# A change to a kernel

A Trainium2 kernel in raw Bass. Each change is traced through the code before it is run; then its result is given, and at the end why.

## The inputs

From the reference program:

~~~python
kernel_name = 'mk_vit_tower_cls_d2_tok_img768_r4_ea8677'
~~~

The reference program's inputs, by name, type and shape:

~~~text
x: float32 [32, 3, 96, 96]
cls_tok: float32 [1, 1, 192]
L0_tok_W: float32 [768, 192]
L0_tok_b: float32 [192]
L0_tok_positions: float32 [1, 192, 14, 14]
L0_tok_cls_embedding: float32 [1, 1, 192]
L0_attn_A_w1: float32 [192, 384]
L0_attn_A_b1: float32 [384]
L0_attn_A_w2: float32 [384, 16]
L0_attn_A_b2: float32 [16]
L0_attn_B_w1: float32 [192, 384]
L0_attn_B_b1: float32 [384]
L0_attn_B_w2: float32 [384, 16]
L0_attn_B_b2: float32 [16]
L0_attn_C_w1: float32 [192, 384]
L0_attn_C_b1: float32 [384]
L0_attn_C_w2: float32 [384, 16]
L0_attn_C_b2: float32 [16]
L0_attn_d_w1: float32 [192, 192]
L0_attn_d_b1: float32 [192]
L0_attn_d_w2: float32 [192, 192]
L0_attn_d_b2: float32 [192]
L0_attn_D_param: float32 [192]
L0_attn_log_dt: float32 [192]
L0_ffn_Wr: float32 [8, 192]
L0_ffn_Wi: float32 [8, 768, 192]
L0_ffn_bi: float32 [8, 768]
L0_ffn_Wo: float32 [8, 192, 768]
L0_ffn_bo: float32 [8, 192]
L1_attn_down_W: float32 [192, 96]
L1_attn_down_b: float32 [96]
L1_attn_up_W: float32 [96, 192]
L1_attn_up_b: float32 [192]
L1_attn_f_in_W: float32 [96, 384]
L1_attn_f_conv_w: float32 [192, 4]
L1_attn_f_conv_b: float32 [192]
L1_attn_f_xproj_W: float32 [192, 56]
L1_attn_f_dt_W: float32 [24, 192]
L1_attn_f_dt_b: float32 [192]
L1_attn_f_A_log: float32 [192, 16]
L1_attn_f_D: float32 [192]
L1_attn_f_out_W: float32 [192, 96]
L1_attn_f_ln_g: float32 [96]
L1_attn_f_ln_b: float32 [96]
L1_attn_b_in_W: float32 [96, 384]
L1_attn_b_conv_w: float32 [192, 4]
L1_attn_b_conv_b: float32 [192]
L1_attn_b_xproj_W: float32 [192, 56]
L1_attn_b_dt_W: float32 [24, 192]
L1_attn_b_dt_b: float32 [192]
L1_attn_b_A_log: float32 [192, 16]
L1_attn_b_D: float32 [192]
L1_attn_b_out_W: float32 [192, 96]
L1_attn_b_ln_g: float32 [96]
L1_attn_b_ln_b: float32 [96]
L1_ffn_router_w: float32 [8, 192]
L1_ffn_router_b: float32 [8]
L1_ffn_expert_w: float32 [8, 192, 192]
L1_ffn_expert_b: float32 [8, 192]
~~~

## The kernel

This version passes the check below. Parts that the changes do not touch are left out, as marked.

~~~python
import numpy as np
import concourse.bass as bass
from concourse import mybir
from contextlib import ExitStack
BATCH, SEQ, D = 32, 38, 192
GROUPS = 4
IMG = BATCH // GROUPS
T = IMG * SEQ
HALF = T // 2
GRID = 6
NP = GRID * GRID
KP, PDIM = 6, 128
DM, DR = 128, 64
PK = T + HALF
NSEQ = PK // SEQ
NS = 16
NC = 2
STEPS = NS // NC
FB = 128 // NS
QB = 2
MAIN_BLOCKS, FEAT_BLOCKS = DM // FB, D // FB
# ... lines 22 to 27 stand in the diff
BN, RANK = 96, 24
TILES, TW = 3, 102
STARTS = (0, 101, 202)
# ... lines 31 to 33 left out
PAIRS = GROUPS * TILES * TW * 2
CAP_BLOCKS = -(-GROUPS * TILES * TW // 128)
# ... lines 36 to 40 left out
def _layout(widths):
    at, out = 0, {}
# ... lines 43 to 46 left out
PAD = DM + DR + 2 * DR
# ... lines 48 to 53 left out
W128 = [
    ("ident", 128), ("gsum", 128 + MAIN_BLOCKS - 1), ("gsumr", 128 + DR + REST_BLOCKS - 1), ("d_w2", PAD), ("rank", EXPERTS),
    ("r_w", EXPERTS), ("eoff", EXPERTS), ("blk", CAP_BLOCKS), ("below", EXPERTS * EXPERTS), ("bid", BLOCKS), ("tri", TW),
    ("down", BN), ("down_b", 1), ("up", D), ("up_b", 2),
]
for _d in "fb":
# ... lines 60 to 70 stand in the diff
SEG64 = [0, ATR["r_w"][0], ATR["down"][0], C64]
class Signal:
    def __init__(self, sem, per_group, start=0):
        self.sem, self.per_group, self.start = sem, per_group, start
    def after(self, g, k):
        return g * self.per_group + (self.start + k)
def later(signal):
    return Signal(signal.sem, signal.per_group, GROUPS * signal.per_group)
class Stage:
    pass
def vit_tower(nc, x_p, c128a, c64a, c128, c64, sel_d, ex_m, ex_r, ex_b, out_m, out_r):
    fp32, bf16, i32, u32 = mybir.dt.float32, mybir.dt.bfloat16, mybir.dt.int32, mybir.dt.uint32
    ALU, ACT, AX = mybir.AluOpType, mybir.ActivationFunctionType, mybir.AxisListType
    with ExitStack() as ctx:
        def sb(name, shape, dt=fp32):
            return ctx.enter_context(nc.sbuf_tensor(name, shape, dt))
        def sem(name):
            return ctx.enter_context(nc.semaphore(name))
        def sig(name, per_group):
            return Signal(sem(name), per_group)
# ... lines 91 to 102 left out
        WX = sb("WX", [128, 3, FFN + FT * D + FT])
# ... lines 104 to 109 left out
        def cm(name, a=0, b=None, p=128, p0=0):
            buf, (at, width) = (CMA, ATA[name]) if name in ATA else (CM, AT[name])
            return buf[p0:p, at + a:at + (width if b is None else b)]
        def cr(name, a=0, b=None):
            buf, (at, width) = (CRA, ATRA[name]) if name in ATRA else (CR, ATR[name])
            return buf[:, at + a:at + (width if b is None else b)]
# ... lines 116 to 119 left out
        P, M, Q = Stage(), Stage(), Stage()
# ... lines 121 to 134 left out
        def gate_buffers(s, name):
            s.LWK = sb(name + "_LW", [128, T])
            s.LW = s.LWK[0:EXPERTS, :]
# ... lines 138 to 145 stand in the diff
            s.DL = sb(name + "_DL", [128, PK])
            s.UP = sb(name + "_UP", [128, PK])
# ... lines 148 to 152 left out
        norm_buffers(P, "p")
        norm_buffers(Q, "q")
# ... lines 155 to 160 stand in the diff
        xp = sb("xp", [128, KP, IMG * NP])
        HID = sb("HID", [128, 10, T])
        HIDrK = sb("HIDr", [128, T])
        HIDr = HIDrK[0:DR, :]
        HB = sb("HB", [BN, T])
        ZS = sb("ZS", [128, PK])
        YS = sb("YS", [BN, 2, T])
        Om = sb("Om", [128, T])
        Or = sb("Or", [DR, T])
        dAK, BBK = (sb(x, [128, SLOTS * QB * T]) for x in ("dA", "BB"))
# ... lines 171 to 209 left out
        L.Cm, L.Cr, L.VE, L.RS, L.SQm, L.SQr, L.Xm, L.Xr = P.Cm, P.Cr, P.VE, P.RS, P.SQm, P.SQr, M.Xm, M.Xr
        L.Hm, L.Hr, L.HrK, L.XrK, L.SQrK = P.Hm, P.Hr, P.HrK, M.XrK, P.SQrK
        HBm, HBr = HID[:, 0, :], HID[0:DR, 1, :]
        PS = ctx.enter_context(nc.psum_tensor("PS", [128, 8, 512], fp32))
        B_BANK, C_BANK, A_BANK = 0, 2, 5
        Y_BANK = 3
        HIDDEN_BANKS = (4, 4, 4, 4, 7, 4, 4, 7, 4, 4, 7)
        HIDDEN_BEFORE = (None, 0, 1, 2, None, 3, 5, 4, 6, 8, None)
# ... lines 218 to 223 stand in the diff
        keep_d = nc.dram_tensor("keep_d", [GROUPS, TW, TILES * (2 * EXPERTS + 4)], fp32, kind="Internal").ap()
        s_const = [sem(f"s_const{i}") for i in range(3)]
# ... lines 226 to 232 left out
        out_rows = [sem(f"out_rows{i}") for i in range(3)]
        h_loaded, keep_loaded, gathered = sig("h_loaded", 32), sig("keep_loaded", 16), sig("gathered", 16 * 2 * TILES)
# ... lines 235 to 241 stand in the diff
            s.ln_log, s.ln_rstd, s.ln_x = sig(n + "_ln_log", count), sig(n + "_ln_rstd", count), sig(n + "_ln_x", count)
# ... lines 243 to 249 stand in the diff
            s.scanned, s.prod_ready, s.summed = (sig(n + x, count * STEPS) for x in ("_scanned", "_prod_ready", "_summed"))
            s.w_ready = sig(n + "_w_ready", count)
        norm_signals(P, "p", 1)
        norm_signals(M, "m", 1)
        for s, was in ((L, M), (Q, P)):
            s.ln_mean, s.ln_var, s.ln_centred, s.ln_squares = (later(x) for x in (was.ln_mean, was.ln_var, was.ln_centred, was.ln_squares))
# ... lines 256 to 262 stand in the diff
        landed = [sig(f"landed{i}", 2 * 32 * QSTEPS // SLOTS) for i in range(SLOTS)]
        b_times_w, decay_ready = sig("b_times_w", 2 * QSTEPS), sig("decay_ready", 2 * QSTEPS)
        q_scanned, q_product, q_summed = (sig(x, 2 * QSTEPS) for x in ("q_scanned", "q_product", "q_summed"))
        bc_mm, bc_copied, y_taken = sig("bc_mm", 4), sig("bc_copied", 4), sig("y_taken", 2)
        P.residual, M.residual, Q.residual = sig("p_residual", 1), sig("m_residual", 1), sig("q_residual", 1)
        P.chain, M.chain, Q.chain = sig("p_chain", 6), sig("m_chain", M_CHAIN), sig("q_chain", 19)
# ... lines 269 to 272 left out
        scan_out, y1_added = sig("scan_out", 1), sig("y1_added", STEPS)
# ... lines 274 to 277 left out
        rows_ready, rows_chain, mixed = sig("rows_ready", 1), sig("rows_chain", 3), sig("mixed", TILES)
# ... lines 279 to 281 left out
        abs_ready = sig("abs_ready", 1)
# ... lines 283 to 289 stand in the diff
        dt24_mm, dt24_ready, dt_mm, dt_raw = sig("dt24_mm", 2), sig("dt24_ready", 2), sig("dt_mm", 2), sig("dt_raw", 2)
# ... lines 291 to 345 left out
        def _(sp):
# ... lines 347 to 358 left out
            def first(s, p, m):
# ... lines 360 to 375 left out
            sp.wait_ge(scattered.sem, scattered.after(GROUPS, 0))
            def load_block(i, p):
# ... lines 378 to 385 left out
                sp.dma_start(WX[:, p, :], ex_m[bass.ds(expert, 1), :, :].rearrange("e p n -> p (e n)")).then_inc(s_weights[p], 16)
# ... lines 387 to 395 left out
            sp.wait_ge(h_stored.sem, h_stored.after(GROUPS, 0))
            load_h(0)
            def load_next(g):
                sp.wait_ge(mixed.sem, mixed.after(g, TILES))
# ... lines 400 to 402 left out
            def store(g):
                sp.wait_ge(final.sem, final.after(g, 1))
                sp.dma_start(out_m[bass.ds(g, 1), :, :].rearrange("g p t -> p (g t)"), Om[:, :]).then_inc(stored.sem, 16)
                sp.dma_start(out_r[bass.ds(g, 1), :, :].rearrange("g p t -> p (g t)"), Or[:, :]).then_inc(stored.sem, 16)
            def store_end(g):
                sp.wait_ge(stored.sem, stored.after(g, 32))
                sp.sem_inc(out_free.sem, 1)
            def write_rows(g, k):
                sp.wait_ge(Q.w_ready.sem, Q.w_ready.after(g, k + 1))
                for kind, x in enumerate((DIRS[k].DL, DIRS[k].WV)):
                    sp.dma_start(rows_d[k, kind, 0:DM, :], x[:, 0:T]).then_inc(rows_written.sem, 16)
                    sp.dma_start(rows_d[k, kind, DM:D, 0:HALF], x[0:DR, T:PK]).then_inc(rows_written.sem, 16)
                    sp.dma_start(rows_d[k, kind, DM:D, HALF:T], x[DR:128, T:PK]).then_inc(rows_written.sem, 16)
                sp.wait_ge(rows_written.sem, rows_written.after(g, 96 * (k + 1)))
            def read_rows(g, k, c):
                n, slot = k * QSTEPS + c, c % SLOTS
                if n >= SLOTS or not is_first(g):
                    sp.wait_ge(q_scanned.sem, q_scanned.after(g, n - SLOTS + 1))
                for kind, ring in enumerate((dAq, BBq)):
                    rows, per, j = rows_d[k, kind, 0:DM, :], MAIN_BLOCKS, c * QB
                    if j >= MAIN_BLOCKS:
                        rows, per, j = rows_d[k, kind, DM:D, :], REST_BLOCKS, j - MAIN_BLOCKS
# ... lines 425 to 430 stand in the diff
                for c in range(QSTEPS):
                    read_rows(g, 0, c)
                    if c == 7 and g >= 2:
                        store(g - 2)
                if g >= 2:
                    store_end(g - 2)
# ... lines 437 to 447 stand in the diff
            nc.gpsimd.memset(ones_d[:, :], 1.0 / D)
            nc.gpsimd.memset(ones_bn[:, :], 1.0 / BN)
# ... lines 450 to 472 left out
            def first(s, p, m):
# ... lines 474 to 511 left out
            def product_step(g, k, c):
# ... lines 513 to 518 left out
                nc.gpsimd.tensor_tensor(PRq[:, c % 2], STq[:, c % 2], DIRS[k].Cw.unsqueeze(1).broadcast_to([128, QB, T]),
                                        ALU.mult).then_inc(q_product.sem, 1)
            def part_a(g, tail):
                if g is not None:
                    for c in range(QSTEPS):
                        product_step(g, 0, c)
                        h = HOOKS.get(c)
                        if not is_last(g):
                            if h == 2:
                                pool.wait_ge(rows_ready.sem, rows_ready.after(g + 1, 1))
# ... lines 529 to 538 stand in the diff
            act.dma_start(SELF[:, :], sel_d[:, :]).then_inc(s_sel, 16)
            act.wait_ge(s_const[0], 64)
# ... lines 541 to 544 left out
            nc.scalar.activation(posb_m[:, :], cm("posm"), ACT.Identity, bias=cm("tok_b", 0, 1))
            nc.scalar.activation(posb_r[:, :], cm("posr", p=DR), ACT.Identity, bias=cm("tok_b", 1, 2, p=DR)).then_inc(prep_act, 1)
# ... lines 547 to 554 left out
            def power(s, rows, var, log, rstd, g, k):
                nc.scalar.activation(s.VE[0:rows, :], var, ACT.Ln, bias=eps_col[0:rows, :]).then_inc(log.sem, 1)
                act.wait_ge(log.sem, log.after(g, k))
                nc.scalar.activation(s.RS[0:rows, :], s.VE[0:rows, :], ACT.Exp, scale=-0.5).then_inc(rstd.sem, 1)
            def both_rstd(p, m):
                parts = [(s, g, bank) for s, g, bank in ((M, m, 7), (P, p, 4)) if g is not None]
                for s, g, bank in parts:
                    act.wait_ge(s.ln_var.sem, s.ln_var.after(g, 1))
                    nc.scalar.activation(s.VE[:, :], PS[:, bank, 0:T], ACT.Ln, bias=eps_col[:, :]).then_inc(s.ln_log.sem, 1)
# ... lines 564 to 569 left out
            def copy_set(s, g, i, buf, bank, bias):
                act.wait_ge(s.set_mm.sem, s.set_mm.after(g, i + 1))
                kw = {} if bias is None else {"bias": bias}
                nc.scalar.activation(s.V[:, :], PS[:, bank, 0:T], ACT.Identity, **kw).then_inc(s.set_copied.sem, 1)
                nc.scalar.activation(s.S3[:, buf, :], PS[:, bank, 0:T], ACT.Identity, **kw).then_inc(s.set_copied.sem, 1)
            def logits(s, g, bank, bias):
                act.wait_ge(s.logits_mm.sem, s.logits_mm.after(g, 1))
                kw = {} if bias is None else {"bias": bias}
                nc.scalar.activation(s.LW, PS[0:EXPERTS, bank, 0:T], ACT.Identity, **kw).then_inc(s.logits_ready.sem, 1)
# ... lines 579 to 581 left out
            def hidden(g, first, last):
                for j in range(first, last):
                    act.wait_ge(hid_mm.sem, hid_mm.after(g, j + 1))
                    dst, rows = (HID[:, j, :], 128) if j < 10 else (HIDr, DR)
                    nc.scalar.activation(dst, PS[0:rows, HIDDEN_BANKS[j], 0:T], ACT.Silu,
                                         bias=cm("m1_b", j, j + 1, p=rows)).then_inc(hid_ready.sem, 1)
            def in_copies(g, k):
                act.wait_ge(in_mm.sem, in_mm.after(g, k + 1))
                nc.scalar.activation(XS, PS[:, X_BANK, 0:PK], ACT.Copy).then_inc(in_copied.sem, 1)
# ... lines 591 to 597 left out
            def projected(g, k):
                act.wait_ge(dt24_mm.sem, dt24_mm.after(g, k + 1))
                nc.scalar.activation(DT24, PS[0:RANK, Z_BANK[k], 0:T], ACT.Copy).then_inc(dt24_ready.sem, 1)
                act.wait_ge(bc_mm.sem, bc_mm.after(g, 2 * k + 1))
                nc.scalar.activation(DIRS[k].Bw, PS[:, X_BANK, 0:T], ACT.Copy).then_inc(bc_copied.sem, 1)
            def raw_steps(g, k):
                d = "fb"[k]
                act.wait_ge(bc_mm.sem, bc_mm.after(g, 2 * k + 2))
                nc.scalar.activation(DIRS[k].Cw, PS[:, X_BANK, 0:T], ACT.Copy).then_inc(bc_copied.sem, 1)
# ... lines 607 to 610 left out
            def softplus(g, k):
# ... lines 612 to 615 left out
                nc.scalar.activation(LZ, s.OM[:, :], ACT.Ln, bias=1.0).then_inc(log_dt_ready.sem, 1)
# ... lines 617 to 639 left out
            def output(g, k):
                act.wait_ge(out_mm.sem, out_mm.after(g, k + 1))
                nc.scalar.activation(DIRS[k].YT, PS[0:BN, AFTER_BANK[k], 0:T], ACT.Copy).then_inc(out_copied.sem, 1)
            def output_rstd(g, k):
                act.wait_ge(bn_centred.sem, bn_centred.after(g, k + 1))
                nc.scalar.activation(Q.SQm[0:BN, :], Q.Cm[0:BN, :], ACT.Square).then_inc(bn_squares.sem, 1)
                act.wait_ge(bn_var.sem, bn_var.after(g, k + 1))
                power(Q, BN, PS[0:BN, AFTER_BANK[k], 0:T], bn_log, bn_rstd, g, k + 1)
            def first(s, p, m):
                if s is not None:
                    p_decay(s, 0)
                for c in range(STEPS):
# ... lines 652 to 667 left out
                    if c == 4:
                        if p is not None:
                            hidden(p, 2, 4)
                        if m is not None:
# ... lines 672 to 674 left out
                            nc.scalar.activation(XTOK[0:TW, 0:2, :], PS[0:TW, 4, 0:2 * D].rearrange("p (t n) -> p t n", n=D), ACT.Copy).then_inc(xtok_copied.sem, 1)
                    if c == 5:
                        if m is not None:
                            act.wait_ge(xtok_mm.sem, xtok_mm.after(m, 2))
                            nc.scalar.activation(XTOK[0:TW, 2, :], PS[0:TW, 4, 0:D], ACT.Copy).then_inc(xtok_copied.sem, 1)
# ... lines 680 to 684 left out
                    if c == 7 and p is not None:
                        act.wait_ge(P.set_mm.sem, P.set_mm.after(p, 1))
                        nc.scalar.activation(P.V[:, :], PS[:, 7, 0:T], ACT.Identity, bias=cm("m2_b", 0, 1)).then_inc(P.set_copied.sem, 1)
                        hidden(p, 9, 11)
                if p is not None:
                    if s is not None:
                        act.wait_ge(P.c_bc.sem, P.c_bc.after(s, STEPS))
                    act.wait_ge(abs_ready.sem, abs_ready.after(p, 1))
                    nc.scalar.activation(P.S3[:, 0, :], P.V[:, :], ACT.Copy).then_inc(P.set_copied.sem, 1)
# ... lines 694 to 697 left out
                    nc.scalar.activation(P.UP[DR:128, T:PK], P.Xr[:, HALF:T], ACT.Copy).then_inc(packed_x.sem, 1)
                    act.wait_ge(delta_mm.sem, delta_mm.after(p, 1))
                    if s is not None:
                        act.wait_ge(ap_ready.sem, ap_ready.after(s, STEPS))
                    nc.scalar.activation(P.DL[:, 0:T], PS[:, 7, 0:T], ACT.Sigmoid, bias=cm("d_b2", 0, 1))
                    nc.scalar.activation(P.DL[:, T:PK], PS[:, 7, T:PK], ACT.Sigmoid, bias=cm("d_b2", 1, 2)).then_inc(delta_ready.sem, 1)
            first_pass(act, first)
            def gelus(i, p):
# ... lines 706 to 708 left out
                for h in range(2):
                    act.wait_ge(wide_mm.sem, wide_mm.after(b, h + 1))
                    for j in range(HALF_FT):
                        f = h * HALF_FT + j
                        last = nc.scalar.activation(HX[:, p, f, :], PS[:, WIDE_BANK + 2 * p + h, j * 128:(j + 1) * 128], ACT.Gelu,
                                                    bias=WX[:, p, FFN + FT * D + f:FFN + FT * D + f + 1])
                    last.then_inc(gelu_ready.sem, 1)
            over_blocks(act, gelus)
            def part_a(g, tail):
                for n in range(QSTEPS):
# ... lines 719 to 725 left out
                    if tail is not None:
# ... lines 727 to 730 left out
                        if c == 4:
                            squares(Q, tail, 0)
# ... lines 733 to 738 stand in the diff
                            nc.scalar.activation(Q.gate[0:TW, 7], Q.gate[0:TW, 6], ACT.Exp).then_inc(shift_exp.sem, 1)
                    if g is not None:
# ... lines 741 to 748 left out
            def part_b(g, tail, nxt):
                for n in range(QSTEPS):
# ... lines 751 to 755 left out
                    if g is not None:
                        if c == 0:
# ... lines 758 to 762 left out
                            nc.scalar.activation(HBr, L.Hr[:, :], ACT.Copy).then_inc(hb_copied.sem, 1)
                        if c == 1:
                            output_rstd(g, 0)
                    if nxt is not None:
# ... lines 767 to 769 left out
                        if c == 3:
                            act.wait_ge(bott_mm.sem, bott_mm.after(nxt, 1))
                            nc.scalar.activation(HB[:, :], PS[0:BN, 5, 0:T], ACT.Identity, bias=cm("down_b", p=BN)).then_inc(bott_ready.sem, 1)
# ... lines 773 to 781 left out
            second_pass(act, part_a, part_b)
        @block.vector
# ... lines 784 to 790 stand in the diff
            nc.vector.memset(ones_row[0:1, :], 1.0).then_inc(blank, 1)
# ... lines 792 to 803 left out
            def centre(s, src, g, li, bank):
                dve.wait_ge(s.ln_mean.sem, s.ln_mean.after(g, li + 1))
                nc.vector.tensor_tensor(s.Cm[:, :], src.Hm[:, :], PS[:, bank, 0:T], ALU.subtract).then_inc(s.ln_centred.sem, 1)
                nc.vector.tensor_tensor(s.Cr[:, :], src.Hr[:, :], PS[0:DR, bank, 0:T], ALU.subtract).then_inc(s.ln_centred.sem, 1)
            def scale(s, g, li):
                dve.wait_ge(s.ln_rstd.sem, s.ln_rstd.after(g, li + 1))
                nc.vector.tensor_tensor(s.Xm[:, :], s.Cm[:, :], s.RS[:, :], ALU.mult)
                nc.vector.tensor_tensor(s.Xr[:, :], s.Cr[:, :], s.RS[0:DR, :], ALU.mult).then_inc(s.ln_x.sem, 1)
# ... lines 812 to 826 left out
            def gates_top(s, g, bank):
# ... lines 828 to 843 left out
                if s is Q:
                    nc.vector.tensor_tensor(s.gate[0:TW, 6], L, over(m1), ALU.subtract).then_inc(shift_ready.sem, 1)
            def gates_weights(s, g):
# ... lines 847 to 856 left out
                nc.vector.tensor_tensor(w, oh1, oh2, ALU.add).then_inc(s.gates_ready.sem, 1)
# ... lines 858 to 864 left out
            def give_slots(g):
# ... lines 866 to 868 left out
                link(M, g, nc.vector.tensor_tensor(pos, PS[0:TW, 7, 0:TILES * EXPERTS].rearrange("p (t e) -> p t e", e=EXPERTS),
                                                   run[:, :].unsqueeze(1).broadcast_to([TW, TILES, EXPERTS]), ALU.add))
                nc.vector.tensor_tensor(run[:, :], run[:, :], PS[0:TW, 7, TILES * EXPERTS:(TILES + 1) * EXPERTS], ALU.add)
# ... lines 872 to 875 left out
                nc.vector.tensor_copy(slot_u[:, :, :], KEEP[:, :, 2 * EXPERTS + 2:2 * EXPERTS + 4]).then_inc(slots_ready.sem, 1)
# ... lines 877 to 887 stand in the diff
            def scan_step(g, c):
                dve.wait_ge(P.b_bc.sem, P.b_bc.after(g, c + 1))
                nc.vector.tensor_tensor(BB[:, c % 2], P.WV[:, :].unsqueeze(1).broadcast_to([128, NC, PK]),
# ... lines 891 to 911 left out
            def direction_step(g, k, c):
                n, slot, back = k * QSTEPS + c, c % SLOTS, k == 1
# ... lines 914 to 921 left out
                nc.vector.tensor_tensor_scan(flat(STq[:, c % 2], back), flat(dAq[:, slot], back),
                                             flat(BBq[:, slot], back), 0.0, ALU.mult, ALU.add).then_inc(q_scanned.sem, 1)
            def tokens(g):
                for k in range(2):
                    Hs, rows, pos, cls, bank = ((P.Hm, 128, posb_m, "cls_m", 7), (P.Hr, DR, posb_r, "cls_r", 4))[k]
# ... lines 927 to 946 left out
            def first_scan_output(g, before):
# ... lines 948 to 950 left out
                dve.wait_ge(y1_added.sem, y1_added.after(g, STEPS))
# ... lines 952 to 981 left out
            def steps(g, k):
# ... lines 983 to 991 left out
                first = slice(SEQ - 1, SEQ) if k == 1 else slice(0, 1)
                nc.vector.memset(seqs(s.DL[:, :])[:, :, first], RESTART).then_inc(Q.w_ready.sem, 1)
            def gated_output(g, k):
                d, s = "fb"[k], DIRS[k]
                dve.wait_ge(q_summed.sem, q_summed.after(g, (k + 1) * QSTEPS))
# ... lines 997 to 1003 left out
            def output_centre(g, k):
                dve.wait_ge(out_copied.sem, out_copied.after(g, k + 1))
                dve.wait_ge(bn_mean.sem, bn_mean.after(g, k + 1))
                nc.vector.tensor_tensor(Q.Cm[0:BN, :], DIRS[k].YT, PS[0:BN, AFTER_BANK[k], 0:T], ALU.subtract).then_inc(bn_centred.sem, 1)
# ... lines 1008 to 1014 left out
            def first(s, p, m):
# ... lines 1016 to 1063 left out
            used, blocks, start, delta, end, last_b = (counts[:, j, :] for j in range(6))
            which, expert, before, place, place2 = (block_f[:, j, :] for j in range(5))
            dve.wait_ge(slots_ready.sem, slots_ready.after(GROUPS, 0))
# ... lines 1067 to 1125 left out
            def combine(g):
                dve.wait_ge(gathered.sem, gathered.after(g, 16 * 2 * TILES))
                for t in range(TILES):
                    last = nc.vector.tensor_scalar(M.ACC[0:TW, t, :], GA[:, t, 0, :], KEEP[:, t, 2 * EXPERTS:2 * EXPERTS + 1], None, ALU.mult)
                last.then_inc(M.acc_started.sem, 1)
                dve.wait_ge(M.acc_started.sem, M.acc_started.after(g, 1))
# ... lines 1132 to 1147 stand in the diff
                dve.wait_ge(final.sem, final.after(g, 1))
            def part_a(g, tail):
                for n in range(QSTEPS):
# ... lines 1151 to 1191 left out
            def part_b(g, tail, nxt):
                for n in range(QSTEPS):
# ... lines 1194 to 1196 left out
                    if n == 0:
                        if tail is not None:
# ... lines 1199 to 1208 stand in the diff
                        if c == 1:
                            dve.wait_ge(M.back_T.sem, M.back_T.after(nxt, 1))
# ... lines 1211 to 1228 left out
                    if g is not None:
                        if c == 1:
# ... lines 1231 to 1238 stand in the diff
        @block.tensor
        def _(pe):
            pe.wait_ge(prep_pool, 1)
            pe.wait_ge(blank, BLANKS + 1)
            pe.wait_ge(sel_ready, 2)
            def mm(out, lhsT, rhs, first, last):
                return nc.tensor.matmul(out, lhsT, rhs, start=first, stop=last)
            def both(out, s, wm, wr):
                mm(out, wm, s.Xm[:, :], True, False)
                return mm(out, wr, s.XrK[:, :], False, True)
            def mean(s, src, g, li, bank):
                mm(PS[:, bank, 0:T], ones_d[:, :], src.Hm[:, :], True, False)
                mm(PS[:, bank, 0:T], ones_d[:, :], src.HrK[:, :], False, True).then_inc(s.ln_mean.sem, 1)
            def variance(s, g, li, bank):
                pe.wait_ge(s.ln_squares.sem, s.ln_squares.after(g, 2 * li + 2))
                mm(PS[:, bank, 0:T], ones_d[:, :], s.SQm, True, False)
                mm(PS[:, bank, 0:T], ones_d[:, :], s.SQrK[:, :], False, True).then_inc(s.ln_var.sem, 1)
# ... lines 1256 to 1281 left out
            def logits(s, g, bank, wm, wr):
                pe.wait_ge(s.ln_x.sem, s.ln_x.after(g, s.ln_x.per_group))
                both(PS[:, bank, 0:T], s, wm, wr).then_inc(s.logits_mm.sem, 1)
            def logits_T(s, g, bank):
                pe.wait_ge(s.logits_ready.sem, s.logits_ready.after(g, 1))
                for t, a in enumerate(STARTS):
                    last = mm(PS[0:TW, bank, t * EXPERTS:(t + 1) * EXPERTS], s.LWK[:, a:a + TW],
                              cm("ident", 0, EXPERTS), True, True)
                last.then_inc(s.logits_T.sem, 1)
            def gates_T(s, g, bank):
                pe.wait_ge(s.gates_ready.sem, s.gates_ready.after(g, 1))
                for t, a in enumerate(STARTS):
# ... lines 1294 to 1305 stand in the diff
                    at = t * D + DM
                    last = nc.tensor.transpose(PS[:, bank_r, a:a + TW], s.ACCK[0:TW, at:at + 128], cm("ident", 0, TW, p=TW))
                last.then_inc(s.back_T.sem, 1)
            def project_half(k, z):
                return packed(PS[:, (X_BANK, Z_BANK[k])[z], :], ("fin", "bin")[k] + ("_x", "_z")[z], HB, BN)
# ... lines 1311 to 1331 left out
            def direction_out(g, k):
                pe.wait_ge(y_gated.sem, y_gated.after(g, k + 1))
                contract(PS[0:BN, AFTER_BANK[k], 0:T], "fb"[k] + "out", DIRS[k].CV[:, 0:T], DIRS[k].GRrK, BN).then_inc(out_mm.sem, 1)
                pe.wait_ge(out_copied.sem, out_copied.after(g, k + 1))
                mm(PS[0:BN, AFTER_BANK[k], 0:T], ones_bn[:, :], DIRS[k].YT, True, True).then_inc(bn_mean.sem, 1)
            def direction_var(g, k):
                pe.wait_ge(bn_squares.sem, bn_squares.after(g, k + 1))
                mm(PS[0:BN, AFTER_BANK[k], 0:T], ones_bn[:, :], Q.SQm[0:BN, :], True, True).then_inc(bn_var.sem, 1)
            def sum_step(g, k, c):
# ... lines 1341 to 1344 left out
                for i in range(QB):
                    j, x = c * QB + i, PRq[:, c % 2, i, :]
                    if j < MAIN_BLOCKS:
                        at = MAIN_BLOCKS - 1 - j
                        last = mm(PS[:, Y_BANK, 0:T], cm("gsum", at, at + 128), x, j == 0, j == MAIN_BLOCKS - 1)
                    else:
                        at = FEAT_BLOCKS - 1 - j
# ... lines 1352 to 1354 left out
            def token_rows(g, tiles):
                for t in tiles:
                    a, col = STARTS[t], t % 2 * D
# ... lines 1358 to 1373 left out
            def first(s, p, m):
# ... lines 1375 to 1492 left out
            def narrow(i, p):
# ... lines 1494 to 1499 left out
                for f in range(FT):
                    w = FFN + f * D
                    last = mm(out, HX[:, p, f, :], WX[:, p, w:w + D], False, f == FT - 1)
# ... lines 1503 to 1509 left out
                    narrow(*previous(i, p))
# ... lines 1511 to 1528 stand in the diff
                    project_half(1, 0)
# ... lines 1530 to 1533 left out
                if tail is not None:
                    sum_step(tail, 1, QSTEPS - 1)
                for n in range(QSTEPS):
# ... lines 1537 to 1548 left out
                    if tail is not None:
                        if c == 1:
                            direction_var(tail, 1)
                        if c == 2:
                            pe.wait_ge(y_sum.sem, y_sum.after(tail, 1))
                            mm(PS[:, 5, 0:T], cm("up", 0, DM, p=BN), YS[:, 0, :], True, True)
                            mm(PS[:, 4, 0:T], cm("up", DM, DM + 128, p=BN), YS[:, 0, :], True, True).then_inc(up_proj.sem, 1)
# ... lines 1556 to 1562 left out
                if tail is not None:
                    gates_T(Q, tail, 5)
            def part_b(g, tail, nxt):
                if g is not None:
# ... lines 1567 to 1581 stand in the diff
                        direction_var(g, 0)
# ... lines 1583 to 1589 stand in the diff
                            pe.wait_ge(M.residual.sem, M.residual.after(nxt, 1))
                            mean(L, L, nxt, 0, 5)
                        if c == 2:
                            variance(L, nxt, 0, 5)
                        if c == 3:
                            pe.wait_ge(L.ln_x.sem, L.ln_x.after(nxt, 1))
                            both(PS[0:BN, 5, 0:T], L, cm("down"), cr("down")).then_inc(bott_mm.sem, 1)
                            pe.wait_ge(bott_ready.sem, bott_ready.after(nxt, 1))
                            if g is not None:
# ... lines 1599 to 1616 stand in the diff
    return a.reshape(a.shape[0], -1)
def _main_rest(v):
    v = np.asarray(v).reshape(D, -1)
    return np.concatenate([v[0:DM], np.concatenate([v[DM:D], v[DM:D]])], axis=1)
def _main_zero(v):
    v = np.asarray(v)
    out = np.zeros((128, 2, v.shape[1]), np.float32)
    out[:, 0], out[0:DR, 1] = v[0:DM], v[DM:D]
# ... lines 1625 to 1631 left out
def _arrays(inp):
    I = {k: np.asarray(v) for k, v in inp.items()}
# ... lines 1634 to 1637 left out
    def put(name, a):
        a = _rows(a)
        buf, (at, width) = (c128a, ATA[name]) if name in ATA else (c128, AT[name])
        assert a.shape[1] == width, (name, a.shape, width)
        buf[0:a.shape[0], at:at + width] = a
    def put_both(name, w):
        w = _rows(w)
        put(name, w[0:DM])
        buf, (at, width) = (c64a, ATRA[name]) if name in ATRA else (c64, ATR[name])
        buf[:, at:at + width] = w[DM:D]
# ... lines 1648 to 1679 left out
    bias = [_state_columns([I[a + "A_b2"][None], I[a + "B_b2"][None]]), _state_columns([I[a + "C_b2"][None], none[0:1]])]
# ... lines 1681 to 1704 left out
    for d in "fb":
# ... lines 1706 to 1711 left out
        for h, tail in enumerate(("", "_r")):
# ... lines 1713 to 1715 left out
        put(d + "dtw", with_blanks(I[p + "dt_W"]))
        put(d + "dtb", _main_rest(I[p + "dt_b"]))
        put(d + "Alog", np.concatenate([a.reshape(FB, -1, NS).transpose(2, 0, 1).reshape(128, -1) for a in (I[p + "A_log"][0:DM], I[p + "A_log"][DM:D])], axis=1))
        put(d + "Dp", _main_rest(I[p + "D"]))
        ow = _main_zero(I[p + "out_W"])
        put(d + "out", ow[:, 0])
        put(d + "out_r", ow[:, 1])
# ... lines 1723 to 1729 stand in the diff
    return {"x_p": x_p, "c128a": c128a, "c64a": c64a, "c128": c128, "c64": c64, "sel_d": sel, "ex_m": ex_m, "ex_r": ex_r, "ex_b": ex_b}
def kernel(**inputs):
# ... lines 1732 to 1735 left out
    args = [nc.dram_tensor(n, a.shape, mybir.dt.from_np(a.dtype), kind="ExternalInput").ap() for n, a in arrays.items()]
    out_m = nc.dram_tensor("out_m", (GROUPS, DM, T), mybir.dt.float32, kind="ExternalOutput").ap()
    out_r = nc.dram_tensor("out_r", (GROUPS, DR, T), mybir.dt.float32, kind="ExternalOutput").ap()
# ... lines 1739 to 1742 left out
~~~

## The check

Each version is built for the chip and then run in the instruction-level simulator with its race detector on. The run must end, and the outputs must be finite and agree with the reference within bounds. A version can fail by a data race, a semaphore race, a deadlock, NaN or inf, wrong values, a read of memory that it has not written, or a refusal by the build. The simulator fills memory that was never written with NaN and refuses most reads of bytes that still belong to an earlier tile.

## Change 1, to the kernel above

~~~diff
--- before.py
+++ after.py
@@ -22,6 +22,7 @@
 REST_BLOCKS = FEAT_BLOCKS - MAIN_BLOCKS
 QSTEPS = FEAT_BLOCKS // QB
 SLOTS, AHEAD = 4, 2
+MIX_PARTS, MIX_FROM = 6, 4
 HOOKS = {0: 0, 1: 1, 2: 2, 3: 3, 5: 4, 6: 5, 7: 6, 8: 7}
 EXPERTS, FFN = 8, 768
 FT = FFN // 128
@@ -60,11 +61,11 @@
     W128 += [(_d + "in_x", PAD), (_d + "in_z", PAD), (_d + "cw", 8), (_d + "cb", 2), (_d + "xdt", RANK), (_d + "xb", NBLK), (_d + "xc", NBLK),
              (_d + "xdt_r", RANK), (_d + "xb_r", NBLK), (_d + "xc_r", NBLK), (_d + "dtw", PAD), (_d + "dtb", 2),
              (_d + "Dp", 2), (_d + "out", BN), (_d + "out_r", BN), (_d + "lng", 2)]
-W128 += [("er_w", EXPERTS), ("er_b", 1), ("ew", EXPERTS * D), ("eb", D)]
+W128 += [("er_w", EXPERTS), ("er_b", 1), ("eb", D), ("ew", EXPERTS * D), ("ewp", EXPERTS // 2 * D), ("end", DR)]
 ATA, C128A = _layout(W128A)
 AT, C128 = _layout(W128)
 W64A = [("m1_w", 1344), ("blank", DR)]
-W64 = [("d_w2", PAD), ("r_w", EXPERTS), ("down", BN), ("er_w", EXPERTS), ("ew", EXPERTS * D)]
+W64 = [("d_w2", PAD), ("r_w", EXPERTS), ("down", BN), ("er_w", EXPERTS), ("end", 128)]
 ATRA, C64A = _layout(W64A)
 ATR, C64 = _layout(W64)
 SEG128 = [0, AT["rank"][0], AT["down"][0], C128]
@@ -138,8 +139,6 @@
             s.gateK = sb(name + "_gate", [128, 12 * TILES * EXPERTS])
             s.gate = s.gateK[:, 0:8 * TILES * EXPERTS].rearrange("p (j t e) -> p j t e", j=8, t=TILES)
             s.gs = sb(name + "_gs", [128, 8, TILES])
-            s.ACCK = sb(name + "_ACC", [128, TILES * D + DR])
-            s.ACC = s.ACCK[:, 0:TILES * D].rearrange("p (t n) -> p t n", t=TILES)
         def scan_buffers(s, name):
             s.V = sb(name + "_V", [NBLK, T])
             s.R = sb(name + "_R", [NBLK, T])
@@ -155,6 +154,9 @@
         M.Cm, M.Cr, M.VE, M.RS, M.SQm, M.SQr, M.SQrK = Q.Cm, Q.Cr, Q.VE, Q.RS, Q.SQm, Q.SQr, Q.SQrK
         gate_buffers(M, "m")
         gate_buffers(Q, "q")
+        M.ACCK = sb("m_ACC", [128, TILES * D + DR])
+        M.ACC = M.ACCK[:, 0:TILES * D].rearrange("p (t n) -> p t n", t=TILES)
+        GX = WX[:, :, :].rearrange("p b n -> p (b n)")[:, 0:(EXPERTS + EXPERTS // 2) * T].rearrange("p (e t) -> p e t", t=T)
         scan_buffers(P, "p")
         scan_buffers(Q, "q")
         P.S3 = sb("p_S3", [NBLK, 2, T], bf16)
@@ -218,6 +220,7 @@
         X_BANK, Z_BANK, AFTER_BANK = 6, (5, 7), (7, 5)
         slots_d = nc.dram_tensor("slots_d", [EXPERTS * CAP_BLOCKS * 128, D], fp32, kind="Internal").ap()
         outs_d = nc.dram_tensor("outs_d", [BLOCKS * 128, D], fp32, kind="Internal").ap()
+        gates_d = nc.dram_tensor("gates_d", [EXPERTS, T], fp32, kind="Internal").ap()
         rows_d = nc.dram_tensor("rows_d", [2, 2, D, T], fp32, kind="Internal").ap()
         h_md = nc.dram_tensor("h_md", [GROUPS, DM, T], fp32, kind="Internal").ap()
         h_rd = nc.dram_tensor("h_rd", [GROUPS, DR, T], fp32, kind="Internal").ap()
@@ -235,7 +238,7 @@
         stored, out_free = sig("stored", 32), sig("out_free", 1)
         sel_ready, prep_pool, prep_act = sem("sel_ready"), sem("prep_pool"), sem("prep_act")
         blank = sem("blank")
-        BLANKS = 20
+        BLANKS = 19
         def norm_signals(s, n, count):
             s.ln_mean, s.ln_var = sig(n + "_ln_mean", count), sig(n + "_ln_var", count)
             s.ln_centred, s.ln_squares = sig(n + "_ln_centred", 2 * count), sig(n + "_ln_squares", 2 * count)
@@ -243,7 +246,6 @@
         def gate_signals(s, n):
             s.logits_mm, s.logits_ready, s.logits_T = sig(n + "_logits_mm", 1), sig(n + "_logits_ready", 1), sig(n + "_logits_T", 1)
             s.gap_ready, s.ratio_ready = sig(n + "_gap_ready", 1), sig(n + "_ratio_ready", 1)
-            s.acc_started, s.back_T = sig(n + "_acc_started", 1), sig(n + "_back_T", 1)
         def scan_signals(s, n, count):
             s.set_mm, s.set_copied, s.set_ready = sig(n + "_set_mm", 2), sig(n + "_set_copied", 4), sig(n + "_set_ready", 2)
             s.b_bc, s.c_bc, s.da_ready, s.b_read = (sig(n + x, count * STEPS) for x in ("_b_bc", "_c_bc", "_da_ready", "_b_read"))
@@ -256,7 +258,8 @@
             s.ln_log, s.ln_rstd, s.ln_x = later(was.ln_log), later(was.ln_rstd), later(was.ln_x)
         gate_signals(M, "m")
         gate_signals(Q, "q")
-        Q.gates_ready, Q.gates_T, Q.gates_T_ready, Q.bias_mm = (sig("q_" + x, 1) for x in ("gates_ready", "gates_T", "gates_T_ready", "bias_mm"))
+        M.acc_started, M.back_T = sig("m_acc_started", 1), sig("m_back_T", 1)
+        Q.gates_ready, Q.gates_T, Q.gates_T_ready = (sig("q_" + x, 1) for x in ("gates_ready", "gates_T", "gates_T_ready"))
         scan_signals(P, "p", 1)
         Q.w_ready = sig("q_w_ready", 2)
         rows_written = sig("rows_written", 2 * 96)
@@ -283,7 +286,8 @@
         delta_mm, delta_ready, packed_x = sig("delta_mm", 1), sig("delta_ready", 1), sig("packed_x", 1)
         a_bc = sig("a_bc", STEPS)
         ap_ready, b_times_a = sig("ap_ready", STEPS), sig("b_times_a", STEPS)
-        lin_mm, lin_acc = sig("lin_mm", TILES * EXPERTS // 2), sig("lin_acc", TILES * EXPERTS)
+        gates_out, gates_in = sig("gates_out", 16), sig("gates_in", 48)
+        x_doubled, x_gated, mix_mm = sig("x_doubled", 1), sig("x_gated", MIX_PARTS), sig("mix_mm", 1)
         shift_ready, shift_exp = sig("shift_ready", 1), sig("shift_exp", 1)
         bott_mm, bott_ready = sig("bott_mm", 1), sig("bott_ready", 1)
         in_mm, in_copied, conv_ready, u_ready = sig("in_mm", 2), sig("in_copied", 2), sig("conv_ready", 2), sig("u_ready", 2)
@@ -425,6 +429,16 @@
                     rows = rows.rearrange("(i j) t -> i j t", j=per)[:, j:j + QB, :].rearrange("i j t -> i (j t)")
                     sp.dma_start(ring[:, slot].rearrange("p b t -> p (b t)"),
                                  rows.unsqueeze(0).broadcast_to([NS, FB, QB * T])).then_inc(landed[slot].sem, 16)
+            def write_gates(g):
+                sp.wait_ge(Q.gates_T_ready.sem, Q.gates_T_ready.after(g, 1))
+                sp.dma_start(gates_d[:, :], Q.LW).then_inc(gates_out.sem, 16)
+            def read_gates(g):
+                sp.wait_ge(gates_out.sem, gates_out.after(g, 16))
+                sp.dma_start(GX[:, 0:EXPERTS, :].rearrange("p e t -> p (e t)"),
+                             gates_d.rearrange("e t -> (e t)").unsqueeze(0).broadcast_to([128, EXPERTS * T])).then_inc(gates_in.sem, 16)
+                for h in range(2):
+                    every = gates_d.rearrange("(e h) t -> h e t", h=2)[h:h + 1, :, :]
+                    sp.dma_start(GX[h * DR:(h + 1) * DR, EXPERTS:, :], every.broadcast_to([DR, EXPERTS // 2, T])).then_inc(gates_in.sem, 16)
             load_next(0)
             for g in range(GROUPS):
                 write_rows(g, 0)
@@ -437,11 +451,18 @@
                 write_rows(g, 1)
                 for c in range(QSTEPS):
                     read_rows(g, 1, c)
+                    if g and c == SLOTS:
+                        write_gates(g - 1)
+                    if g and c == SLOTS + 1:
+                        read_gates(g - 1)
                 if g + 2 < GROUPS:
                     load_next(g + 1)
-            for g in range(GROUPS - 2, GROUPS):
-                store(g)
-                store_end(g)
+            store(GROUPS - 2)
+            store_end(GROUPS - 2)
+            write_gates(GROUPS - 1)
+            read_gates(GROUPS - 1)
+            store(GROUPS - 1)
+            store_end(GROUPS - 1)
         @block.gpsimd
         def _(pool):
             pool.sem_inc(out_free.sem, 1)
@@ -529,10 +550,18 @@
                                 pool.sem_inc(turn_taken, 1)
                             if h in (2, 3, 4):
                                 gather(g + 1, (h - 2,))
+            def gate_inputs(g, part):
+                pool.wait_ge(gates_in.sem, gates_in.after(g, 48))
+                pool.wait_ge(x_doubled.sem, x_doubled.after(g, 1))
+                x = Q.Xm if 2 * part < EXPERTS else Q.XrK
+                nc.gpsimd.tensor_tensor(GX[:, 2 * part:2 * part + 2, :], GX[:, 2 * part:2 * part + 2, :],
+                                        x[:, :].unsqueeze(1).broadcast_to([128, 2, T]), ALU.mult).then_inc(x_gated.sem, 1)
             def part_b(g, tail, nxt):
-                if g is not None:
-                    for c in range(QSTEPS):
+                for c in range(QSTEPS):
+                    if g is not None:
                         product_step(g, 1, c)
+                    if tail is not None and 0 <= c - MIX_FROM < MIX_PARTS:
+                        gate_inputs(tail, c - MIX_FROM)
             second_pass(pool, part_a, part_b)
         @block.scalar
         def _(act):
@@ -733,6 +762,7 @@
                             rstd(Q, tail, 0, 5)
                         if c == 6:
                             logits(Q, tail, 5, cm("er_b", p=EXPERTS))
+                            nc.scalar.activation(Q.XrK[DR:128, :], Q.Xr, ACT.Copy).then_inc(x_doubled.sem, 1)
                         if c == 7:
                             ratio(Q, tail)
                             act.wait_ge(shift_ready.sem, shift_ready.after(tail, 1))
@@ -784,7 +814,7 @@
         def _(dve):
             for part in (CRA[DR:128, :], CR[DR:128, :], P.HrK[DR:128, :], P.XrK[DR:128, :], P.SQrK[DR:128, :], HIDrK[DR:128, :],
                          M.HrK[DR:128, :], M.XrK[DR:128, :], Q.SQrK[DR:128, :], M.LWK[:, :], M.gateK[:, :], M.ACCK[:, :],
-                         Q.HrK[DR:128, :], Q.XrK[DR:128, :], Q.LWK[:, :], Q.gateK[:, :], Q.ACCK[:, :],
+                         Q.HrK[DR:128, :], Q.XrK[DR:128, :], Q.LWK[:, :], Q.gateK[:, :],
                          XT[0:DR, :, 1, :], WXB[:, :, :], ones_row[:, :]):
                 nc.vector.memset(part, 0.0).then_inc(blank, 1)
             dve.wait_ge(blank, BLANKS)
@@ -877,11 +907,6 @@
             def gates_rows(s, g, bank):
                 dve.wait_ge(s.gates_T.sem, s.gates_T.after(g, 1))
                 nc.vector.tensor_copy(s.LW, PS[0:EXPERTS, bank, 0:T]).then_inc(s.gates_T_ready.sem, 1)
-            def start_sum(s, g, bank01, bank2):
-                dve.wait_ge(s.bias_mm.sem, s.bias_mm.after(g, 1))
-                nc.vector.tensor_copy(s.ACC[0:TW, 0:2, :], PS[0:TW, bank01, 0:2 * D].rearrange("p (t n) -> p t n", n=D))
-                nc.vector.tensor_copy(s.ACC[0:TW, 2, :], PS[0:TW, bank2, 0:D]).then_inc(s.acc_started.sem, 1)
-                dve.wait_ge(s.acc_started.sem, s.acc_started.after(g, 1))
             def flat(ap, back):
                 ap = ap.rearrange("p n t -> p (n t)")
                 return ap[:, ::-1] if back else ap
@@ -1132,16 +1157,8 @@
                 for t in range(TILES):
                     nc.vector.scalar_tensor_tensor(M.ACC[0:TW, t, :], GA[:, t, 1, :], KEEP[:, t, 2 * EXPERTS + 1:2 * EXPERTS + 2],
                                                    M.ACC[0:TW, t, :], ALU.mult, ALU.add).then_inc(mixed.sem, 1)
-            def second_mixture(g, u):
-                t, j = u // 4, u % 4
-                dve.wait_ge(lin_mm.sem, lin_mm.after(g, u + 1))
-                for e in (2 * j, 2 * j + 1):
-                    nc.vector.scalar_tensor_tensor(Q.ACC[0:TW, t, :], PS[0:TW, (4, 7)[u % 2], (e % 2) * D:(e % 2 + 1) * D],
-                                                   Q.gate[0:TW, 5, t, e:e + 1], Q.ACC[0:TW, t, :],
-                                                   ALU.mult, ALU.add).then_inc(lin_acc.sem, 1)
-                    dve.wait_ge(lin_acc.sem, lin_acc.after(g, t * EXPERTS + e + 1))
             def add_mixture(g):
-                dve.wait_ge(Q.back_T.sem, Q.back_T.after(g, 1))
+                dve.wait_ge(mix_mm.sem, mix_mm.after(g, 1))
                 dve.wait_ge(out_free.sem, out_free.after(g, 1))
                 nc.vector.tensor_tensor(Om[:, :], Q.Hm[:, :], PS[:, 7, 0:T], ALU.add)
                 nc.vector.tensor_tensor(Or[:, :], Q.Hr[:, :], PS[0:DR, 4, 0:T], ALU.add).then_inc(final.sem, 1)
@@ -1199,10 +1216,6 @@
                             gates_rows(Q, tail, 5)
                         if g is not None:
                             gated_output(g, 0)
-                    if tail is not None and c is not None and c >= 2:
-                        second_mixture(tail, 2 * c - 4)
-                    if tail is not None and c == 0:
-                        start_sum(Q, tail, 5, 4)
                     if nxt is not None:
                         if c == 0:
                             combine(nxt)
@@ -1231,8 +1244,6 @@
                             output_centre(g, 0)
                         if c == 2:
                             output_norm(g, 0)
-                    if tail is not None and c is not None and c >= 2:
-                        second_mixture(tail, 2 * c - 3)
                 if is_last(tail):
                     add_mixture(tail)
             second_pass(dve, part_a, part_b)
@@ -1294,12 +1305,6 @@
                     at = (5 * TILES + t) * EXPERTS
                     last = nc.tensor.transpose(PS[:, bank, a:a + TW], s.gateK[0:TW, at:at + 128], cm("ident", 0, TW, p=TW))
                 last.then_inc(s.gates_T.sem, 1)
-            def biases(s, g, bank01, bank2, bias):
-                pe.wait_ge(s.gates_T_ready.sem, s.gates_T_ready.after(g, 1))
-                for t, a in enumerate(STARTS):
-                    out = PS[0:TW, bank01, t * D:(t + 1) * D] if t < 2 else PS[0:TW, bank2, 0:D]
-                    last = mm(out, s.LWK[:, a:a + TW], bias, True, True)
-                last.then_inc(s.bias_mm.sem, 1)
             def back(s, g, bank_m, bank_r):
                 for t, a in enumerate(STARTS):
                     nc.tensor.transpose(PS[:, bank_m, a:a + TW], s.ACC[0:TW, t, 0:DM], cm("ident", 0, TW, p=TW))
@@ -1511,18 +1516,21 @@
             turn(0, 0)
             over_blocks(pe, experts)
             narrow(BLOCKS // 3 - 1, 2)
-            def second_mixture(g, beside, u):
-                t, j, bank = u // 4, u % 4, (4, 7)[u % 2]
-                if u == 0:
-                    pe.wait_ge(Q.acc_started.sem, Q.acc_started.after(g, 1))
-                elif u == 1:
+            def mixture(g, beside, part):
+                def into(name, col, x, first, last):
+                    mm(PS[:, 7, 0:T], cm(name, col, col + 128), x, first, last)
+                    return mm(PS[:, 4, 0:T], cm(name, col + 128, col + 256), x, first, last)
+                if part == 0:
                     if beside is not None:
                         pe.wait_ge(bn_log.sem, bn_log.after(beside, 1))
-                elif u >= 2:
-                    pe.wait_ge(lin_acc.sem, lin_acc.after(g, 2 * (u - 1)))
-                a = STARTS[t]
-                mm(PS[0:TW, bank, 0:2 * D], Q.Xm[:, a:a + TW], cm("ew", 2 * j * D, 2 * (j + 1) * D), True, False)
-                mm(PS[0:TW, bank, 0:2 * D], Q.XrK[:, a:a + TW], cr("ew", 2 * j * D, 2 * (j + 1) * D), False, True).then_inc(lin_mm.sem, 1)
+                    pe.wait_ge(Q.gates_T_ready.sem, Q.gates_T_ready.after(g, 1))
+                    into("eb", 0, Q.LWK[:, :], True, False)
+                pe.wait_ge(x_gated.sem, x_gated.after(g, part + 1))
+                for i in (2 * part, 2 * part + 1):
+                    name, at = ("ew", i) if i < EXPERTS else ("ewp", i - EXPERTS)
+                    last = into(name, at * D, GX[:, i, :], False, part == MIX_PARTS - 1 and i % 2 == 1)
+                if part == MIX_PARTS - 1:
+                    last.then_inc(mix_mm.sem, 1)
             def part_a(g, tail):
                 if g is not None:
                     pe.wait_ge(bc_copied.sem, bc_copied.after(g, 2))
@@ -1567,15 +1575,11 @@
                     sum_step(g, 0, QSTEPS - 1)
                 for n in range(QSTEPS):
                     c = HOOKS.get(n)
-                    if tail is not None and c == 0:
-                        biases(Q, tail, 5, 4, cm("eb"))
                     if g is not None:
                         if c == 0:
                             direction_out(g, 0)
                     if nxt is not None and c == 5:
                         project_steps(nxt, 0)
-                    if tail is not None and c is not None and 2 <= c < STEPS - 1:
-                        second_mixture(tail, g, 2 * c - 2)
                     if g is not None and n:
                         sum_step(g, 1, n - 1)
                     if g is not None and c == 1:
@@ -1583,7 +1587,7 @@
                     if nxt is not None:
                         if c == 0:
                             if tail is not None:
-                                pe.wait_ge(Q.acc_started.sem, Q.acc_started.after(tail, 1))
+                                pe.wait_ge(Q.gates_T_ready.sem, Q.gates_T_ready.after(tail, 1))
                             pe.wait_ge(mixed.sem, mixed.after(nxt, TILES))
                             back(M, nxt, 5, 6)
                         if c == 1:
@@ -1599,18 +1603,10 @@
                                 pe.wait_ge(bc_copied.sem, bc_copied.after(g, 4))
                             project_half(0, 0)
                             project_half(0, 1).then_inc(in_mm.sem, 1)
-                    if tail is not None:
-                        if c == 0:
-                            second_mixture(tail, g, 0)
-                        if c == 1:
-                            second_mixture(tail, g, 1)
-                        if c is not None and 2 <= c < STEPS - 1:
-                            second_mixture(tail, g, 2 * c - 1)
+                    if tail is not None and 0 <= n - MIX_FROM - 1 < MIX_PARTS:
+                        mixture(tail, g, n - MIX_FROM - 1)
                     if nxt is not None and c == 4:
                         project_states(nxt, 0)
-                if tail is not None:
-                    pe.wait_ge(lin_acc.sem, lin_acc.after(tail, TILES * EXPERTS))
-                    back(Q, tail, 7, 4)
             second_pass(pe, part_a, part_b)
 def _rows(a):
     a = np.asarray(a)
@@ -1723,7 +1719,9 @@
         put(d + "lng", np.stack([I[p + "ln_g"], I[p + "ln_b"]], axis=1))
     put_both("er_w", I["L1_ffn_router_w"].T)
     put("er_b", I["L1_ffn_router_b"][:, None])
-    put_both("ew", I["L1_ffn_expert_w"].transpose(2, 0, 1))
+    ew = I["L1_ffn_expert_w"].transpose(2, 0, 1)
+    put("ew", ew[0:DM])
+    put("ewp", np.concatenate([ew[DM:D, 0::2], ew[DM:D, 1::2]]))
     put("eb", I["L1_ffn_expert_b"])
     r, n = np.arange(128)[:, None], np.arange(2 * NS)[None, :]
     sel = ((r % 32 == n) & (r // 32 != 1)).astype(np.float32)
~~~

### Trace

1. Hunks in order.
 - Constants `MIX_PARTS, MIX_FROM = 6, 4`.
 - W128 becomes eb, ew, ewp (768), end (64). W64 loses ew and gains end (128).
 - `Q.ACCK` goes and `M.ACCK` stays. `GX` is a view of WX, [128, 12, 304].
 - `gates_d` [8, 304] in DRAM. BLANKS is 19.
 - Signals acc_started and back_T are for M only. bias_mm, lin_mm, lin_acc go. gates_out 16, gates_in 48, x_doubled 1, x_gated 6, mix_mm 1 arrive.
 - SP: write_gates, read_gates and their calls. Pool: gate_inputs in part_b. ACT: copy into `Q.XrK[DR:128, :]`.
 - DVE: start_sum and second_mixture go; add_mixture waits mix_mm.
 - PE: biases, second_mixture and `back(Q, tail, 7, 4)` go; `mixture` accumulates in banks 7 and 4.
 - Host: ew and ewp are packed.

2. Constant layout. `into` reads columns `col` to `col + 256` of a 192-wide block, 64 past it. eb spills into ew, each ew block into the next, the last ew into ewp, and the last ewp (576 + 256 = 832) exactly fills 768 + 64 of "end". Spilled columns reach only rows 64 to 127 of bank 4, and `Or` reads `PS[0:DR, 4, 0:T]`. Does the 128-wide er_w still fit? In W64 it is 8 + 128, in W128 er_b and eb follow. The fill of "end" is in lines left out; it can affect only unread output rows.

3. Host arithmetic. `ew[0:DM]` is 8·192 = 1536 columns; ewp stacks two [64, 4, 192] arrays into 768, so the width assertion holds. Row h·64+r of ewp block e is expert 2e+h. `gates_d.rearrange("(e h) t -> h e t", h=2)[h:h+1]` puts gate 2e+h in the same half. The x for parts 4 and 5 is XrK, whose halves both hold Xr. The sum over experts of W_e(gate·x), plus eb times gates, is the old mixture.

4. Blanks. The tuple holds 6 + 6 + 4 + 3 = 19 entries, equal to BLANKS, so both `wait_ge(blank, BLANKS)` and the PE's BLANKS + 1 are met. Semaphores: five removed (Q acc_started, Q back_T, bias_mm, lin_mm, lin_acc), five added. Constants shrink in CR by 1408 columns, grow in CM by 832, and an ACC buffer of 640 columns goes, so space falls.

5. GX bounds and first write. WX is 3·(768+1152+6) = 5778 columns, GX needs 3648. All 12 blocks are written: 0 to 7 by the first DMA, 8 to 11 by one DMA per half. Could the expert pass still read WX? Q.gates_T_ready of group 0 needs PE `gates_T`, issued after the last `narrow`; the Trainium skill on TensorE says matmuls complete in program order, and narrow itself follows the gelus that read the WX biases. Whether a left-out line aliases WX elsewhere is not visible.

6. Gate DMAs. The write waits `Q.gates_T_ready.after(g, 1)`; the read waits gates_out 16(g+1) before reading gates_d. The three reads share gates_in, and Pool waits the full 48(g+1). No later increment can fill that count: the next group's reads sit behind the next gates_T_ready, which lies behind this group's mixture on PE. This is needed, as the Trainium skill on DMA says partial counts prove nothing and queue order does not order DMAs.

7. GX reuse. Group g+1's DMA could overwrite GX while PE reads group g. gates_T(g+1) follows mixture(g) in PE order and its completion leads to gates_T_ready(g+1), which SP awaits. Pool's writes are closed by PE's x_gated waits. The same chain protects gates_d and Q.LW, including the PE read of LWK that moved from n=0 to n=5.

8. Pool loop. QSTEPS = 24/2 = 12. `0 <= c - 4 < 6` gives parts 0..5 at c = 4..9, covering blocks 0 to 11. Operands are SBUF only, in place with equal patterns: legal on GpSimd. x_gated reaches 6(g+1). Is Q.Xm visible? Pool waits x_doubled, which ACT raises after `logits` waited logits_mm, itself behind PE's ln_x wait.

9. XrK upper half. ACT writes it just after `logits(Q, tail, ...)`, whose wait on logits_mm proves PE's read is finished. A later logits pass multiplies those rows by CR[64:128], blanked to zero. The next group's overwrite needs logits_mm(g+1), after mixture(g) and so after Pool's six reads. An activation shifting partitions 0..63 to 64..127 is also made for `P.UP[DR:128, T:PK]`, and both starts are quadrant boundaries.

10. PE loop and banks. `n - 5` gives parts 0..5 at n = 5..10. Part 0 starts both banks with `True`; 12 blocks accumulate; stop falls on i = 11; mix_mm rides on the last matmul to bank 4, in order behind bank 7. Bank 7's earlier user is direction 0's variance, whose reader ends at bn_log(beside, 1), awaited. Bank 4's earlier users are the up projection, read for the residual before logits, and then `logits_T`, read by DVE's `gates_top`; both reads come before gates_T_ready. Do other matmuls enter 4 or 7 between n=5 and n=10? Printed ones use 5, 6 and Y_BANK 3. The steps' banks (project_steps, project_states) stand in lines left out; removed u = 6..11 used 4 and 7 across the same hooks.

11. Bank 5. biases and start_sum left, and `back(M, nxt, 5, 6)` now waits Q.gates_T_ready, raised by gates_rows, the last reader of bank 5. Closed. The removed lin_acc wait at the end guarded DVE reads of banks 4 and 7 by code that no longer exists; later reads are add_mixture's, behind mix_mm.

12. With g None, mixture(3) has no bn_log wait. Could add_mixture(2) still read bank 7? It reads Q.Hm, which DVE must do before residual(3) replaces it, and gates_rows(3) follows. The exact line is left out, yet the data order forces it.

13. Deadlock. For g = 1, SP issues read_rows c = 0..4 and then waits gates_T_ready(0). DVE raises that at n = 0 of part_b, with PE's gates_T already at the end of part_a; no row with c ≥ 5 is needed. read_gates follows row 5, which needs scan 1 only. Pool halts at c = 4 after its product; PE at n = 5 needs sum step 4, whose product Pool already issued. Scans may stall two ahead, and all resume when gates_in lands. At the end, SP runs store(2), store_end(2), write_gates(3), read_gates(3), store(3); final(2) needs only mix_mm(2), and add_mixture(3) needs out_free from store_end(2). No cycle. Putting both stores before write_gates(3) would have hung, and that is avoided.

14. Weighing. No fault followed to failure. The riskiest access is the DMA into GX over WX, closed by `sp.wait_ge(Q.gates_T_ready.sem, Q.gates_T_ready.after(g, 1))` behind PE's order. The residual risk is in unseen aliases of WX and unseen bank uses. The forecast is a pass.

Verdict before the run: it passes the check (chance of passing: 82 in 100).

### Result

The version passed the check. It also gave the right result on a Trainium2 chip.

## Why change 1 passed

A near version failed with a data race:

~~~text
RaceCondition: Single-core race (core 0)
WRITE(q_LW) without proper synchronization with prior op READ(q_LW) which is PE instruction #2043, but this WRITE is only synchronized with PE instructions through #2041.
Prior Instruction I-7347 :  PE Matmult out=[dt.float32@PS_set+2048:[[4096, 128], [1, 304]]] in=[dt.float32@q_LW_set:[[304, 128], [1, 304]], dt.float32@CM_set+4901:[[7333, 128], [1, 128]]] start_tensor_calc=True stop_tensor_calc=False tile_size=(128, 128) tile_position=(0, 0) 
Current Instruction I-5112 : DVE TensorCopy wait:S[q_gates_T]>=4 out=[dt.float32@q_LW_set:[[304, 8], [1, 304]]] in=[dt.float32@PS_set+2560:[[4096, 8], [1, 304]]]  update:S[q_gates_T_ready]++1
~~~

From that version to this one:

~~~diff
--- before.py
+++ after.py
@@ -1524,4 +1524,5 @@
                     if beside is not None:
                         pe.wait_ge(bn_log.sem, bn_log.after(beside, 1))
+                    pe.wait_ge(Q.gates_T_ready.sem, Q.gates_T_ready.after(g, 1))
                     into("eb", 0, Q.LWK[:, :], True, False)
                 pe.wait_ge(x_gated.sem, x_gated.after(g, part + 1))
~~~

The tightest place is the eb matmuls' read of `Q.LWK` on PE for the last group. `gates_T` closes part_a; DVE's `gates_rows` then copies the gates into `s.LW`; `into("eb", 0, Q.LWK[:, :], True, False)` reads them. With `g` and `nxt` both None, neither the `bn_log` wait nor the wait before `back(M, nxt, 5, 6)` runs, and `x_gated` is awaited only after the eb matmuls. So one line orders the read: `pe.wait_ge(Q.gates_T_ready.sem, Q.gates_T_ready.after(g, 1))`.

The near version lacks just that line. Its message pairs PE #2043, out at `PS_set+2048` (2048/512 = bank 4, the second eb matmul), with the DVE TensorCopy from `PS_set+2560` (bank 5) into `q_LW`, waiting `S[q_gates_T]>=4`: group 3. DVE is ordered only through #2041, likely the last transpose of `gates_T`. The read therefore ran ahead of the write of its own gates; it would likely see the logits that ACT put in the same `s.LW`. A chip run of the near version: not run.

The rule comes from the message and the skill's overview: engines run independently and are ordered only through semaphores.

The trace in hindsight. The forecast was right, but no step isolates the deciding read: `Q.LWK` by the eb matmuls of group 3, in the same group as its write. Step 7 names that read only for reuse by the next group.

Step 7, "The same chain protects gates_d and Q.LW": for `Q.LW` the first overwrite is ACT's `logits` of g+1, before gates_T_ready(g+1); logits_mm(g+1), behind mixture(g) on PE, orders it.

Step 10, "across the same hooks": u = 6..11 stood at c = 4..6, so n = 5..7, while mixture runs n = 5..10.

Step 13, "final(2) needs only mix_mm(2)": `add_mixture` also waits `out_free`, which store_end(1) has raised by then, so the conclusion holds.

Steps 2, 5, 10 and 12 rest partly on left-out lines. The pass settles for the checker the doubts on WX aliases and on banks 4 and 7; the correct chip run agrees on values.

To carry over. When a matmul that reads another engine's copy moves into a new helper, trace its own producer wait for the last group, where waits under `if beside` or `if nxt` drop out; a wait placed after the first matmul does not cover it.
